# A change to a kernel

A Trainium2 kernel in raw Bass. Each change is traced through the code before it is run; then its result is given, and at the end why.

## The inputs

From the reference program:

~~~python
kernel_name = 'mk_recurrent_d1_jaxref_r4_871e61'
~~~

The reference program's inputs, by name, type and shape:

~~~text
L0_attn_x: float32 [4, 2048, 256]
L0_attn_Wq: float32 [256, 256]
L0_attn_bq: float32 [256]
L0_attn_lnq_g: float32 [256]
L0_attn_lnq_b: float32 [256]
L0_attn_Wk: float32 [256, 256]
L0_attn_bk: float32 [256]
L0_attn_lnk_g: float32 [256]
L0_attn_lnk_b: float32 [256]
L0_attn_Wv: float32 [256, 256]
L0_attn_bv: float32 [256]
L0_attn_lnv_g: float32 [256]
L0_attn_lnv_b: float32 [256]
L0_attn_Wphi_q: float32 [256, 256]
L0_attn_bphi_q: float32 [256]
L0_attn_Wphi_k: float32 [256, 256]
L0_attn_bphi_k: float32 [256]
L0_attn_lna_g: float32 [256]
L0_attn_lna_b: float32 [256]
L0_attn_W1: float32 [256, 1024]
L0_attn_b1: float32 [1024]
L0_attn_W2: float32 [1024, 256]
L0_attn_b2: float32 [256]
L0_attn_gamma: float32 []
L0_attn_conv_w: float32 [256, 16, 5]
L0_attn_conv_b: float32 [256]
L0_ffn_ln1_weight: float32 [256]
L0_ffn_ln1_bias: float32 [256]
L0_ffn_ln2_weight: float32 [256]
L0_ffn_ln2_bias: float32 [256]
L0_ffn_qkv_weight: float32 [384, 256]
L0_ffn_proj_weight: float32 [256, 256]
L0_ffn_router_weight: float32 [16, 256]
L0_ffn_moe_w1: float32 [16, 512, 256]
L0_ffn_moe_w2: float32 [16, 256, 512]
~~~

## The kernel

This version passes the check below. Parts that the changes do not touch are left out, as marked.

~~~python
from contextlib import ExitStack
import concourse.bass as bass
from concourse import mybir
F32 = mybir.dt.float32
F32R = mybir.dt.float32r
BF16 = mybir.dt.bfloat16
I32 = mybir.dt.int32
U32 = mybir.dt.uint32
ALU = mybir.AluOpType
ACT = mybir.ActivationFunctionType
AX_X = mybir.AxisListType.X
P = 128
S, NB, E = 4, 2048, 256
HALVES = E // P
T = S * NB
TILES = T // P
BT = NB // P
H, D = 16, 16
KVH, REP = 4, 4
QKV = E + 2 * KVH * D
MLP = 1024
NX, FFN = 16, 512
# ... lines 23 to 25 left out
EPS = 1e-5
# ... lines 27 to 29 left out
class Step:
    def __init__(self, half, odd):
        self.half, self.odd, self.n = half, odd, half * 2 + odd
    def back(self, lag):
        turn = self.odd - lag
        return Step(self.half + turn // 2, turn % 2)
def turns(eng, count, lag, body, reach):
    lead = (reach + 1) // 2
    for t in range(2 * lead):
        body(Step(t // 2, t % 2))
    with eng.Fori(lead, count // 2) as half:
        body(Step(half, 0))
        body(Step(half, 1))
    for t in range(count, count + lag):
        body(Step(t // 2, t % 2))
def exists(step, count):
    return not isinstance(step.n, int) or 0 <= step.n < count
def later(step, k):
    return not isinstance(step.n, int) or step.n >= k
def hold(eng, sem, value, passed):
    eng.wait_ge(sem, value)
    if not isinstance(value, int):
        eng.sem_inc(passed, 1)
class Chain:
    def __init__(self, eng, sem, base=0, passed=None):
        self.eng, self.sem, self.base, self.passed, self.done = eng, sem, base, passed, 0
    def __call__(self, ins, held=None):
        ins.then_inc(self.sem, 1)
        self.done += 1
        value = self.base + self.done
        if self.passed or held:
            hold(self.eng, self.sem, value, self.passed or held)
        else:
            self.eng.wait_ge(self.sem, value)
    def also(self, ins):
        ins.then_inc(self.sem, 1)
        self.done += 1
# ... lines 67 to 75 left out
        mm = pe.matmul(dst, lo, mhi, start=False, stop=end)
    return mm
def build(nc, a, out):
    nc.disable_value_cache = True
    ctx = ExitStack()
    with ctx:
        def sb(name, shape, dt=F32, into=ctx):
            return into.enter_context(nc.sbuf_tensor(name, shape, dt))
# ... lines 84 to 91 stand in the diff
        buf_d = nc.dram_tensor("buf_d", (SLOTS, E), F32).ap()
        h2_d = nc.dram_tensor("h2_d", (SLOTS + P, E), F32).ap()
        ident = sb("ident", [P, P])
# ... lines 95 to 100 left out
        neg_half = sb("neg_half", [P, 4])
        ln1w, ln1b = sb("ln1w", [P, HALVES]), sb("ln1b", [P, HALVES])
        ln2w, ln2b = sb("ln2w", [P, HALVES]), sb("ln2b", [P, HALVES])
# ... lines 104 to 119 left out
        front_only = ExitStack()
        tri = sb("tri", [P, P], BF16, into=front_only)
        ones_b = sb("ones_b", [P, P], BF16, into=front_only)
# ... lines 123 to 131 stand in the diff
        zero_row, zero_fill = sem("zero_row"), sem("zero_fill")
        with ExitStack() as own:
# ... lines 134 to 138 left out
            brow_hi = sb("brow_hi", [1, ROWS], F32R, own)
# ... lines 140 to 146 stand in the diff
                sem("sums_made"), sem("rows_split"), sem("row_two"))
# ... lines 148 to 153 stand in the diff
                def _(pool):
                    pool.memset(wconv[:], 0.0).then_inc(conv_blank, 1)
# ... lines 156 to 163 stand in the diff
                    step(pool.memset(one_col[:], 1.0))
                    step(pool.affine_select(out=ident[:], in_=ident[:], compare_op=ALU.is_equal, fill=0.0,
# ... lines 166 to 194 left out
                @block.sync
# ... lines 196 to 202 stand in the diff
                    load(wphi[:, 0], a["Wphi_q"].rearrange("(j p) n -> p j n", p=P))
                    load(wphi[:, 1], a["Wphi_k"].rearrange("(j p) n -> p j n", p=P))
                    load(w1[:], a["W1"].rearrange("(j p) n -> p j n", p=P))
# ... lines 206 to 214 left out
                    for g in range(H):
                        c = D * (g % 8)
                        sp.dma_start(wconv[c:c + D, g // 8, :, c:c + D], a["conv_t"][g]).then_inc(conv_in, 16)
# ... lines 218 to 226 left out
                def _(act):
                    def load(dst, name):
                        with nc.allow_non_contiguous_dma(reason="vectors down the partitions"):
                            act.dma_start(dst, col(a[name])).then_inc(loaded, 16)
                    for dst, name in ((ln1w[:], "ln1_weight"), (ln1b[:], "ln1_bias"), (ln2w[:], "ln2_weight"),
# ... lines 232 to 234 left out
                                      (b1c[:], "b1")):
# ... lines 236 to 241 stand in the diff
                    act.wait_ge(sums_made, 1)
                    for j in range(HALVES):
                        step(act.activation(w1[:, j], w1[:, j], ACT.Copy, scale=lna[:, 0, j:j + 1]))
# ... lines 245 to 255 stand in the diff
                                      start=j == 0, stop=j == 1)
                    for j in range(HALVES):
                        pe.matmul(bank[3][0:1, 0:E], lnk[:, 1, j:j + 1], wphi[:, 1, j], start=j == 0, stop=j == 1)
                    for n in range(MLP // P):
                        for j in range(HALVES):
# ... lines 261 to 266 stand in the diff
                    dve.wait_ge(loaded, 16 * LOADS)
                    dve.wait_ge(router_in, 16)
                    dve.wait_ge(masks_made, 1)
# ... lines 270 to 275 stand in the diff
                    step(dve.tensor_tensor(phiq_bias[:], bank[2][:, 0:HALVES], bphi[:, 0], ALU.add))
                    step(dve.tensor_tensor(brow[:, ROW_PHIK:ROW_PHIK + E], bank[3][0:1, 0:E], extra[:, 0:E], ALU.add))
                    step(dve.tensor_tensor(b1c[:], bank[4][:, 0:MLP // P], b1c[:], ALU.add))
# ... lines 279 to 287 stand in the diff
                    dve.wait_ge(wa_high, 1)
                    dve.tensor_tensor(wa_s[1][:], wa[:], wa_s[0][:], ALU.subtract).then_inc(wa_high, 1)
                    dve.wait_ge(act_step, 4)
# ... lines 291 to 305 stand in the diff
            score = sb("score", [P, S, H, S], F32, own)
            shifted = sb("shifted", [P, S, H, S], F32, own)
            prob = sb("prob", [P, S, H, S], F32, own)
            top = sb("top", [P, S * H], F32, own)
            total = sb("total", [P, S * H], F32, own)
            attt = sb("attt", [P, HALVES, S * P], F32, own)
            after = [sb(f"after{p}", [P, S, E], F32, own) for p in range(2)]
            stats2 = sb("stats2", [P, S, 6], F32, own)
# ... lines 314 to 320 stand in the diff
            xn1_made = sem("xn1_made")
            xn_turned, xnt_made = sem("xn_turned"), sem("xnt_made")
            qkv_done, qkv_even, qkv_odd = sem("qkv_done"), sem("qkv_even"), sem("qkv_odd")
            mha_step, score_ready, exp_done, prob_made = sem("mha_step"), sem("score_ready"), sem("exp_done"), sem("prob_made")
# ... lines 325 to 335 stand in the diff
            def sums_of(s):
                return bank[6 + s // 2][:, s % 2 * E:(s % 2 + 1) * E]
            with nc.Block() as block:
                @block.sync
                def _(sp):
                    def turn(t):
                        if exists(t, BT):
                            if later(t, 2):
                                sp.wait_ge(xn_made, t.n * S - S)
                            sp.dma_start(x[t.odd][:], rows_of(a["x"], t)).then_inc(x_in[t.odd], 16)
# ... lines 346 to 348 left out
                        if exists(t, BT):
                            sp.wait_ge(after_made, t.n * 2 + 2)
                            sp.dma_start(rows_of(after_d, t), after[t.odd][:]).then_inc(after_out[t.odd], 16)
                            sp.wait_ge(ln2_made, t.n * S + S)
                            sp.dma_start(rows_of(ln2_d, t), ln2[t.odd][:]).then_inc(ln2_out[t.odd], 16)
# ... lines 354 to 356 left out
                    sp.wait_ge(zero_fill, 16 * NX)
                @block.gpsimd
                def _(pool):
                    def inverse_root(out_, var, eps, step, tmp):
                        step(pool.tensor_scalar(tmp, var, eps, None, ALU.add))
                        step(pool.tensor_tensor(out_, tmp, neg_half[:, 0:S], ALU.pow))
                    def turn(t0):
                        t = t0
# ... lines 365 to 379 stand in the diff
                            hold(pool, a_mv, t.n * S + S, pool_passed)
                            step = Chain(pool, a_norm, t.n * A_NORM, pool_passed)
# ... lines 382 to 458 stand in the diff
                            act.wait_ge(a_mv, t.n * S + S)
                            if later(t, 2):
                                act.wait_ge(after_out[t.odd], t.half * 16)
                            for k in range(2):
                                act.activation(after[t.odd][:, 2 * k:2 * k + 2].rearrange("p s e -> p (s e)"), bank[6 + k][:],
                                               ACT.Copy).then_inc(after_made, 1)
                        t = t0
                        if exists(t, BT):
                            keep_qkv(t, 2)
                        t = t0.back(2)
                        if exists(t, BT):
# ... lines 470 to 480 stand in the diff
                        for j in range(HALVES):
                            for s in range(S):
# ... lines 483 to 505 stand in the diff
                            if later(t, 1):
                                pe.wait_ge(attt_made, t.n * 2)
                            pe.wait_ge(weighed_made, t.n * 7 + 7)
                            for j in range(HALVES):
                                for i, (s, u) in enumerate(PAIRS):
                                    part = early[t.odd][:, i] if i < 3 else weighed[:, i - 3]
# ... lines 512 to 517 stand in the diff
                                    mm = pe.matmul(bank[6 + s // 2][:, s % 2 * E:(s % 2 + 1) * E], attt[:, j, s * P:(s + 1) * P],
# ... lines 519 to 559 stand in the diff
                    dve.wait_ge(masked_out, 1)
# ... lines 561 to 568 left out
                    def front_stats(t):
                        dve.wait_ge(x_in[t.odd], t.half * 16 + 16)
                        moments([x[t.odd][:, s] for s in range(S)], stats, mv[t.odd], x_stats, x_mv, t)
                    def residual(t):
                        dve.wait_ge(proj_done, t.n * 2 + 2)
# ... lines 574 to 580 stand in the diff
                        dve.wait_ge(qkv_odd, t.n * 2 + 2)
                        step = Chain(dve, mha_step, t.n * MHA)
                        if later(t, 1):
                            dve.wait_ge(mha_step, t.n * MHA)
                        for i, (s, u) in enumerate(PAIRS):
                            key = q[:, u, E:E + KVH * D].rearrange("p (g d) -> p g d", d=D).unsqueeze(2).to_broadcast((P, KVH, REP, D))
                            mul = dve.tensor_tensor(prod[:, i].rearrange("p (g r d) -> p g r d", r=REP, d=D),
                                                    q[:, s, 0:E].rearrange("p (g r d) -> p g r d", r=REP, d=D), key, ALU.mult)
                        step(mul)
                        return step
                    def scores(t, step):
                        for s in range(S):
                            first = PAIRS.index((s, 0))
                            red = dve.tensor_reduce(score[:, s, :, 0:s + 1].rearrange("p h u -> p u h"),
                                                    prod[:, first:first + s + 1].rearrange("p u (h d) -> p u h d", d=D), AX_X, ALU.add)
                        step(red)
                        step(dve.tensor_reduce(top[:], score[:].rearrange("p s h u -> p (s h) u"), AX_X, ALU.max))
                        dve.tensor_tensor(shifted[:].rearrange("p s h u -> p (s h) u"), score[:].rearrange("p s h u -> p (s h) u"),
                                          top[:].unsqueeze(2).to_broadcast((P, S * H, S)), ALU.subtract).then_inc(score_ready, 1)
                    def weigh(t, step):
                        dve.wait_ge(exp_done, t.n + 1)
                        flat = prob[:].rearrange("p s h u -> p (s h) u")
                        step(dve.tensor_reduce(total[:], flat, AX_X, ALU.add))
                        step(dve.reciprocal(total[:], total[:]))
                        dve.tensor_tensor(flat, flat, total[:].unsqueeze(2).to_broadcast((P, S * H, S)), ALU.mult).then_inc(prob_made, 1)
                        dve.wait_ge(prob_made, t.n + 1)
# ... lines 607 to 613 stand in the diff
                                prob[:, s, :, u].rearrange("p (g r) -> p g r", r=REP).unsqueeze(3).to_broadcast((P, KVH, REP, D)),
# ... lines 615 to 637 stand in the diff
            chosen = sb("chosen", [P, TILES, NX], BF16, own)
            counts = sb("counts", [TILES, NX], F32, own)
            before = sb("before", [TILES, TILES, NX], BF16, own)
# ... lines 641 to 655 left out
            with nc.Block() as block:
# ... lines 657 to 671 left out
                def _(act):
                    act.wait_ge(route_step, SHIFTED)
                    act.activation(odds[:], logit, ACT.Exp).then_inc(odds_made, 1)
                    act.wait_ge(route_step, SECOND + 1)
                    act.activation(second[:], second[:], ACT.Exp).then_inc(second_made, 1)
# ... lines 677 to 737 left out
            sem("conv_done"), sem("c_stats"), sem("c_mv"), sem("c_norm"), sem("an_made"), sem("res_step"))
# ... lines 739 to 745 stand in the diff
        F_CHUNKS = MLP // P
# ... lines 747 to 759 left out
        def attend(first, scatters):
# ... lines 761 to 763 left out
            with ExitStack() as mem:
# ... lines 765 to 847 left out
                with nc.Block() as block:
                    @block.sync
                    def _(sp):
# ... lines 851 to 857 left out
                        def load_tile(job):
                            p = job % 2
                            if job >= 2:
                                sp.wait_ge(scattered[p], 32 * (rounds(job) - 1))
                            sp.dma_start(lt[p][:], tile(ln2_d, job)).then_inc(lt_in[p], 16)
# ... lines 863 to 924 left out
                    def _(pool):
                        pool.memset(vn[:, :, :, P:P + 1].rearrange("p i j c -> p (i j) c"), 1.0).then_inc(vn_ones, 1)
                        def inverse_root(n, mv_, step):
                            width = n[0].shape[-1]
                            step.also(pool.tensor_scalar(n[3], mv_[0], -1.0, None, ALU.mult))
                            step(pool.tensor_scalar(n[2], mv_[1], EPS, None, ALU.add))
                            step(pool.tensor_tensor(n[0], n[2], neg_half[:, 0:width], ALU.pow))
                            step(pool.tensor_tensor(n[1], n[3], n[0], ALU.mult))
# ... lines 933 to 936 left out
                        def scatter(job):
                            p = job % 2
                            pool.wait_ge(lt_in[p], 16 * rounds(job))
                            for k in range(2):
                                pool.indirect_dma_start(buf_d, bass.IndirectOffsetOnAxis(to_row[:, job, k:k + 1], axis=0),
                                                        lt[p][:], None, bounds_check=SLOTS - 1,
                                                        oob_is_err=False).then_inc(scattered[p], 16)
# ... lines 944 to 992 left out
                    def _(act):
                        def silu(job):
                            act.wait_ge(job_mixed, job + 1)
                            act.activation(picked[job % RING][:, 1], picked[job % RING][:, 0], ACT.Tanh, scale=0.5).then_inc(job_silu, 1)
                        def norm_x(b, i):
# ... lines 998 to 1000 left out
                            act.activation(xnb[:, i], xa[g % 2][:, k], ACT.Identity,
                                           bias=xnorm[g % 2][:, 1, k:k + 1], scale=xnorm[g % 2][:, 0, k:k + 1]).then_inc(axn_made, 1)
# ... lines 1003 to 1006 left out
                        def first_loop(b, i):
                            if i < BT:
# ... lines 1009 to 1013 left out
                                act.activation(xtile[i % 2][0].rearrange("p j c -> p (j c)"), bank[X_BANK][:, 0:E], ACT.Copy).then_inc(xt_high, 1)
# ... lines 1015 to 1019 left out
                            if 0 <= k < BT:
# ... lines 1021 to 1026 left out
                                for r in range(3):
# ... lines 1028 to 1032 left out
                                    act.activation(dst, src, ACT.Identity, bias=n[:, 1, r:r + 1],
                                                   scale=n[:, 0, r:r + 1]).then_inc(qkvn_made, 1)
# ... lines 1035 to 1046 left out
                        def phi_q(b, g):
                            act.wait_ge(phiq_done, b * (2 * GROUPS) + 2 * g + 2)
                            for j in range(HALVES):
                                act.activation(tq[:, j, g * GROUP * P:(g + 1) * GROUP * P], bank[PHI_BANKS[g][j]][:], ACT.Tanh,
                                               bias=phiq_bias[:, j:j + 1]).then_inc(tq_made, 1)
# ... lines 1052 to 1621 left out
~~~

## The check

Each version is built for the chip and then run in the instruction-level simulator with its race detector on. The run must end, and the outputs must be finite and agree with the reference within bounds. A version can fail by a data race, a semaphore race, a deadlock, NaN or inf, wrong values, a read of memory that it has not written, or a refusal by the build. The simulator fills memory that was never written with NaN and refuses most reads of bytes that still belong to an earlier tile.

## Change 1, to the kernel above

~~~diff
--- before.py
+++ after.py
@@ -84,8 +84,7 @@
         def sem(name):
             return ctx.enter_context(nc.semaphore(name))
         bank = [ctx.enter_context(nc.psum_tensor(f"bank{i}", [P, 512], F32)) for i in range(8)]
-        dve_passed, pool_passed, pe_passed, sp_passed, act_passed = (
-            sem("dve_passed"), sem("pool_passed"), sem("pe_passed"), sem("sp_passed"), sem("act_passed"))
+        dve_passed, pool_passed = sem("dve_passed"), sem("pool_passed")
         ln2_d = nc.dram_tensor("ln2_d", (T, E), F32).ap()
         after_d = nc.dram_tensor("after_d", (T, E), F32).ap()
         s_d = nc.dram_tensor("s_d", (T, E), F32).ap()
@@ -123,9 +122,10 @@
         earlier = sb("earlier", [TILES, TILES], BF16, into=front_only)
         rank_e = sb("rank_e", [P, NX], into=front_only)
         one_col = sb("one_col", [P, 1], into=front_only)
-        wqkv = sb("wqkv", [P, HALVES, QKV], into=front_only)
+        wqkv = sb("wqkv", [P, HALVES, QKV + NX], into=front_only)
         wproj = sb("wproj", [P, HALVES, E], into=front_only)
-        wrouter = sb("wrouter", [P, HALVES, P], into=front_only)
+        wrouter = sb("wrouter", [P, HALVES, NX], into=front_only)
+        wproj_router = sb("wproj_router", [P, HALVES, NX], into=front_only)
         router_bias = sb("router_bias", [P, NX], into=front_only)
         logits = sb("logits", [P, S, BT, NX], into=front_only)
         zeros = sb("zeros", [P, CAP // P, E], into=front_only)
@@ -140,7 +140,8 @@
             extra = sb("extra", [1, 4 * E], F32, own)
             gamma = sb("gamma", [P, 1], F32, own)
             ones_f = sb("ones_f", [P, P], F32, own)
-            bcast = sb("bcast", [P, 2, HALVES, P], F32, own)
+            bcast = sb("bcast", [P, 3, HALVES, P], F32, own)
+            wproj_t = sb("wproj_t", [P, HALVES, E], F32, own)
             masks_made, loaded, pool_step = sem("masks_made"), sem("loaded"), sem("pool_step")
             conv_blank, conv_in = sem("conv_blank"), sem("conv_in")
             sums_made, rows_split, row_two = (
@@ -148,6 +149,8 @@
             act_step, w1_split, wa_high = sem("act_step"), sem("w1_split"), sem("wa_high")
             zeroed, phi_zero, router_in = sem("zeroed"), sem("phi_zero"), sem("router_in")
             setup_step, rows_blank = sem("setup_step"), sem("rows_blank")
+            wproj_turned, wproj_t_made, router_middled, wproj_routed = (
+                sem("wproj_turned"), sem("wproj_t_made"), sem("router_middled"), sem("wproj_routed"))
             LOADS = 33
             with nc.Block() as block:
                 @block.gpsimd
@@ -156,8 +159,7 @@
                     pool.memset(brow2[:].bitcast(F32), 0.0).then_inc(rows_blank, 1)
                     pool.memset(zeros[:], 0.0).then_inc(zeroed, 1)
                     step = Chain(pool, pool_step)
-                    step(pool.memset(wrouter[:], 0.0))
-                    pool.dma_start(wrouter[:, :, 0:NX], a["router_t"].rearrange("(j p) n -> p j n", p=P)).then_inc(router_in, 16)
+                    pool.dma_start(wrouter[:], a["router_t"].rearrange("(j p) n -> p j n", p=P)).then_inc(router_in, 16)
                     for t in (ident, diag, headmask, headmask_t, tri, earlier, ones_f, ones_b):
                         step(pool.memset(t[:], 1.0))
                     step(pool.memset(neg_half[:], -0.5))
@@ -196,7 +198,7 @@
                 def _(sp):
                     def load(dst, src):
                         sp.dma_start(dst, src).then_inc(loaded, 16)
-                    load(wqkv[:], a["qkv_t"].rearrange("(j p) n -> p j n", p=P))
+                    load(wqkv[:, :, 0:QKV], a["qkv_t"].rearrange("(j p) n -> p j n", p=P))
                     load(wproj[:], a["proj_t"].rearrange("(j p) n -> p j n", p=P))
                     for i, name in enumerate(("Wq", "Wk", "Wv")):
                         load(wa[:, :, i * E:(i + 1) * E], a[name].rearrange("(j p) n -> p j n", p=P))
@@ -236,6 +238,8 @@
                         load(dst, name)
                     act.wait_ge(loaded, 16 * LOADS)
                     act.activation(phik_zero[:], bphi[:, 1], ACT.Tanh).then_inc(phi_zero, 1)
+                    act.wait_ge(wproj_turned, 1)
+                    act.activation(wproj_t[:].rearrange("p c m -> p (c m)"), bank[5][:], ACT.Copy).then_inc(wproj_t_made, 1)
                     step = Chain(act, act_step)
                     step(act.activation(w2_s[0][:], w2[:], ACT.Copy))
                     act.activation(wa_s[0][:], wa[:], ACT.Copy).then_inc(wa_high, 1)
@@ -245,11 +249,16 @@
                     step(act.activation(w1_s[0][:], w1[:], ACT.Copy))
                 @block.tensor
                 def _(pe):
-                    pe.wait_ge(setup_step, 5)
+                    pe.wait_ge(setup_step, 7)
+                    for c in range(HALVES):
+                        for m in range(HALVES):
+                            mm = pe.transpose(bank[5][:, c * E + m * P:c * E + (m + 1) * P], wproj[:, m, c * P:(c + 1) * P], ident[:])
+                    mm.then_inc(wproj_turned, 1)
                     for j in range(HALVES):
-                        pe.matmul(bank[0][:, 0:QKV], bcast[:, 0, j], wqkv[:, j], start=j == 0, stop=j == 1)
-                    for j in range(HALVES):
-                        pe.matmul(bank[1][:, 0:P], bcast[:, 1, j], wrouter[:, j], start=j == 0, stop=j == 1)
+                        pe.matmul(bank[0][:, 0:QKV], bcast[:, 0, j], wqkv[:, j, 0:QKV], start=j == 0, stop=j == 1)
+                    for k in range(2):
+                        for j in range(HALVES):
+                            pe.matmul(bank[1][:, k * NX:(k + 1) * NX], bcast[:, 1 + k, j], wrouter[:, j], start=j == 0, stop=j == 1)
                     for n in range(HALVES):
                         for j in range(HALVES):
                             pe.matmul(bank[2][:, n:n + 1], wphi[:, 0, j, n * P:(n + 1) * P], lnq[:, 1, j:j + 1],
@@ -261,6 +270,13 @@
                             last = pe.matmul(bank[4][:, n:n + 1], w1[:, j, n * P:(n + 1) * P], lna[:, 1, j:j + 1],
                                              start=j == 0, stop=j == 1)
                     last.then_inc(sums_made, 1)
+                    pe.wait_ge(wproj_t_made, 1)
+                    pe.wait_ge(router_middled, HALVES)
+                    for m in range(HALVES):
+                        for c in range(HALVES):
+                            mm = pe.matmul(bank[6][:, m * NX:(m + 1) * NX], wproj_t[:, c, m * P:(m + 1) * P], wqkv[:, c, QKV:QKV + NX],
+                                           start=c == 0, stop=c == 1)
+                    mm.then_inc(wproj_routed, 1)
                 @block.vector
                 def _(dve):
                     step = Chain(dve, setup_step)
@@ -270,6 +286,7 @@
                     for j in range(HALVES):
                         step(dve.tensor_scalar(bcast[:, 0, j], ones_f[:], ln1b[:, j:j + 1], ln1w[:, j:j + 1], ALU.mult, ALU.subtract))
                         step(dve.tensor_scalar(bcast[:, 1, j], ones_f[:], ln2b[:, j:j + 1], None, ALU.mult))
+                        step(dve.tensor_scalar(bcast[:, 2, j], ones_f[:], ln2w[:, j:j + 1], None, ALU.mult))
                     step(dve.tensor_copy(one_rows[:], ones_f[:]))
                     dve.wait_ge(sums_made, 1)
                     step(dve.tensor_copy(router_bias[:], bank[1][:, 0:NX]))
@@ -279,9 +296,11 @@
                     step(dve.tensor_scalar(brow[:, ROW_CONV:ROW_CONV + E], extra[:, E:2 * E], gamma[0:1, 0:1], None, ALU.mult))
                     step(dve.tensor_tensor(brow[:, ROW_OUT:ROW_OUT + E], extra[:, 2 * E:3 * E], extra[:, 3 * E:4 * E], ALU.add))
                     for j in range(HALVES):
-                        for w, g in ((wqkv, ln1w), (wrouter, ln2w)):
-                            step(dve.tensor_scalar(w[:, j], w[:, j], g[:, j:j + 1], None, ALU.mult))
-                        step(dve.scalar_tensor_tensor(wqkv[:, j], bank[0][:, 0:QKV], 1.0 / E, wqkv[:, j], ALU.mult, ALU.add))
+                        step(dve.tensor_scalar(wrouter[:, j], wrouter[:, j], ln2w[:, j:j + 1], None, ALU.mult))
+                        dve.scalar_tensor_tensor(wqkv[:, j, QKV:QKV + NX], bank[1][:, NX:2 * NX], -1.0 / E, wrouter[:, j],
+                                                 ALU.mult, ALU.add).then_inc(router_middled, 1)
+                        step(dve.tensor_scalar(wqkv[:, j, 0:QKV], wqkv[:, j, 0:QKV], ln1w[:, j:j + 1], None, ALU.mult))
+                        step(dve.scalar_tensor_tensor(wqkv[:, j, 0:QKV], bank[0][:, 0:QKV], 1.0 / E, wqkv[:, j, 0:QKV], ALU.mult, ALU.add))
                     dve.tensor_copy(brow_hi[:], brow[:]).then_inc(rows_split, 1)
                     dve.wait_ge(rows_split, 1)
                     dve.tensor_tensor(brow_lo[:], brow[:], brow_hi[:], ALU.subtract).then_inc(rows_split, 1)
@@ -291,15 +310,17 @@
                     dve.tensor_tensor(w1_s[1][:], w1[:], w1_s[0][:], ALU.subtract).then_inc(w1_split, 1)
                     dve.wait_ge(phi_zero, 1)
                     step(dve.tensor_scalar(phik_zero[:], phik_zero[:], 1.0, None, ALU.add))
+                    dve.wait_ge(wproj_routed, 1)
+                    step(dve.tensor_copy(wproj_router[:].rearrange("p m n -> p (m n)"), bank[6][:, 0:HALVES * NX]))
         with ExitStack() as own:
             x = [sb(f"x{p}", [P, S, E], F32, own) for p in range(2)]
             xn = [sb(f"xn{p}", [P, S, E], F32, own) for p in range(2)]
             stats = sb("stats", [P, S, 6], F32, own)
             mv = [sb(f"mv{p}", [P, S, 2], F32, own) for p in range(2)]
-            norm = [sb(f"norm{p}", [P, 8, S], F32, own) for p in range(2)]
+            norm = [sb(f"norm{p}", [P, 10, S], F32, own) for p in range(2)]
             xn1 = sb("xn_twice", [P, S, E], F32, own)
             xnt = sb("xnt", [P, HALVES, S * P], F32, own)
-            qkv = [sb(f"qkv{p}", [P, S, QKV], F32, own) for p in range(2)]
+            qkv = [sb(f"qkv{p}", [P, S, QKV + NX], F32, own) for p in range(2)]
             prod = sb("prod", [P, 10, E], F32, own)
             weighed = sb("weighed", [P, 7, E], F32, own)
             early = [sb(f"early{p}", [P, 3, E], F32, own) for p in range(2)]
@@ -314,7 +335,9 @@
             mv2 = [sb(f"mv2{p}", [P, S, 2], F32, own) for p in range(2)]
             norm2 = [sb(f"norm2{p}", [P, 4, S], F32, own) for p in range(2)]
             ln2 = [sb(f"ln2{p}", [P, S, E], F32, own) for p in range(2)]
-            ln2t = sb("ln2t", [P, HALVES, S * P], F32, own)
+            own_logit = [sb(f"own_logit{p}", [P, S, NX], F32, own) for p in range(2)]
+            att_logit = sb("att_logit", [P, S, NX], F32, own)
+            both_logit = sb("both_logit", [P, S, NX], F32, own)
             PAIRS = [(s, t) for s in range(S) for t in range(s + 1)]
             x_in = [sem("x_in0"), sem("x_in1")]
             x_stats, x_mv, x_norm, xn_made = sem("x_stats"), sem("x_mv"), sem("x_norm"), sem("xn_made")
@@ -325,11 +348,11 @@
             weighed_made = sem("weighed_made")
             att_turned, attt_made, proj_done, after_made = sem("att_turned"), sem("attt_made"), sem("proj_done"), sem("after_made")
             a_stats, a_mv, a_norm, ln2_made = sem("a_stats"), sem("a_mv"), sem("a_norm"), sem("ln2_made")
-            ln2_turned, ln2t_made, router_done = sem("ln2_turned"), sem("ln2t_made"), sem("router_done")
-            xn_used, logit_made = sem("xn_used"), sem("logit_made")
+            own_logit_made, att_logit_made, router_done = sem("own_logit_made"), sem("att_logit_made"), sem("router_done")
+            xn_used, logit_step = sem("xn_used"), sem("logit_step")
             ln2_out, after_out = [sem("ln2_out0"), sem("ln2_out1")], [sem("after_out0"), sem("after_out1")]
             masked_out = sem("masked_out")
-            X_NORM, A_NORM = 8, 4
+            X_NORM, A_NORM, LOGIT = 10, 4, 2
             MHA = 6
             def rows_of(dram, step):
                 return dram.rearrange("(s b p) e -> p b s e", s=S, p=P)[:, bass.ds(step.n, 1)].rearrange("p b s e -> p (b s) e")
@@ -365,15 +388,33 @@
                         if exists(t, BT):
                             mean, var = mv[t.odd][:, :, 0], mv[t.odd][:, :, 1]
                             n = norm[t.odd]
+                            if later(t, 2):
+                                pool.wait_ge(own_logit_made, t.n - 1)
+                                pool.wait_ge(xn_made, t.n * S - S)
                             hold(pool, x_mv, t.n * S + S, pool_passed)
                             step = Chain(pool, x_norm, t.n * X_NORM, pool_passed)
-                            inverse_root(n[:, 0], var, EPS, step, n[:, 3])
-                            step(pool.tensor_tensor(n[:, 4], mean, n[:, 0], ALU.mult))
-                            step(pool.tensor_scalar(n[:, 1], n[:, 4], -1.0, None, ALU.mult))
-                            step(pool.tensor_tensor(n[:, 5], n[:, 0], n[:, 0], ALU.mult))
-                            step(pool.tensor_tensor(n[:, 6], n[:, 5], var, ALU.mult))
-                            inverse_root(n[:, 2], n[:, 6], EPS, step, n[:, 7])
+                            step(pool.tensor_scalar(n[:, 4], var, 1.0 + EPS, EPS * EPS, ALU.mult, ALU.add))
+                            step(pool.tensor_tensor(n[:, 2], n[:, 4], neg_half[:, 0:S], ALU.pow))
+                            step(pool.tensor_scalar(n[:, 5], mean, -1.0, None, ALU.mult))
+                            step(pool.tensor_tensor(n[:, 6], n[:, 5], n[:, 2], ALU.mult))
+                            step(pool.tensor_scalar(n[:, 3], n[:, 6], 1.0, None, ALU.add))
+                            inverse_root(n[:, 0], var, EPS, step, n[:, 7])
+                            step(pool.tensor_tensor(n[:, 1], n[:, 5], n[:, 0], ALU.mult))
+                            step(pool.tensor_tensor(n[:, 8], n[:, 4], n[:, 2], ALU.mult))
+                            step(pool.tensor_tensor(n[:, 9], n[:, 8], n[:, 0], ALU.mult))
                         t = t0.back(2)
+                        if exists(t, BT):
+                            pool.wait_ge(prob_made, t.n + 1)
+                            if later(t, 1):
+                                pool.wait_ge(att_turned, t.n * 2)
+                            for i, (s, u) in enumerate(PAIRS[3:]):
+                                value = qkv[t.odd][:, u, E + KVH * D:QKV].rearrange("p (g d) -> p g d", d=D)
+                                pool.tensor_tensor(
+                                    weighed[:, i].rearrange("p (g r d) -> p g r d", r=REP, d=D),
+                                    value.unsqueeze(2).to_broadcast((P, KVH, REP, D)),
+                                    prob[:, s, :, u].rearrange("p (g r) -> p g r", r=REP).unsqueeze(3).to_broadcast((P, KVH, REP, D)),
+                                    ALU.mult).then_inc(weighed_made, 1)
+                        t = t0.back(3)
                         if exists(t, BT):
                             mean, var = mv2[t.odd][:, :, 0], mv2[t.odd][:, :, 1]
                             n = norm2[t.odd]
@@ -382,77 +423,70 @@
                             inverse_root(n[:, 0], var, EPS, step, n[:, 2])
                             step(pool.tensor_tensor(n[:, 3], mean, n[:, 0], ALU.mult))
                             step(pool.tensor_scalar(n[:, 1], n[:, 3], -1.0, None, ALU.mult))
-                        t = t0.back(1)
-                        if exists(t, BT):
-                            pool.wait_ge(prob_made, t.n + 1)
-                            if later(t, 1):
-                                pool.wait_ge(att_turned, t.n * 2)
-                            for i, (s, u) in enumerate(PAIRS[3:]):
-                                value = qkv[t.odd][:, u, E + KVH * D:].rearrange("p (g d) -> p g d", d=D)
-                                pool.tensor_tensor(
-                                    weighed[:, i].rearrange("p (g r d) -> p g r d", r=REP, d=D),
-                                    value.unsqueeze(2).to_broadcast((P, KVH, REP, D)),
-                                    prob[:, s, :, u].rearrange("p (g r) -> p g r", r=REP).unsqueeze(3).to_broadcast((P, KVH, REP, D)),
-                                    ALU.mult).then_inc(weighed_made, 1)
-                    turns(pool, BT, 2, turn, 4)
+                            hold(pool, att_logit_made, t.n + 1, pool_passed)
+                            hold(pool, own_logit_made, t.n + 1, pool_passed)
+                            step = Chain(pool, logit_step, t.n * LOGIT, pool_passed)
+                            step(pool.tensor_tensor(both_logit[:], own_logit[t.odd][:], att_logit[:], ALU.add))
+                            step(pool.tensor_tensor(logits[:, :, bass.ds(t.n, 1), :].rearrange("p s b n -> p (s b) n"), both_logit[:],
+                                                    n[:, 0].unsqueeze(2).to_broadcast((P, S, NX)), ALU.mult))
+                        t = t0.back(2)
+                        if exists(t, BT):
+                            pool.wait_ge(x_norm, t.n * X_NORM + X_NORM)
+                            pool.tensor_tensor(own_logit[t.odd][:], qkv[t.odd][:, :, QKV:QKV + NX],
+                                               norm[t.odd][:, 9].unsqueeze(2).to_broadcast((P, S, NX)), ALU.mult).then_inc(own_logit_made, 1)
+                    turns(pool, BT, 3, turn, 5)
                 @block.scalar
                 def _(act):
                     def keep_qkv(t, s):
                         act.wait_ge(qkv_done, t.n * S + s + 1)
-                        act.activation(qkv[t.odd][:, s], bank[5 - s % 2][:, 0:QKV], ACT.Copy).then_inc(qkv_even, 1)
+                        act.activation(qkv[t.odd][:, s], bank[5 - s % 2][:, 0:QKV + NX], ACT.Copy).then_inc(qkv_even, 1)
                     def turn(t0):
-                        t = t0.back(3)
-                        if exists(t, BT):
-                            act.wait_ge(ln2_turned, t.n + 1)
+                        t = t0
+                        if exists(t, BT):
+                            act.wait_ge(x_norm, t.n * X_NORM + X_NORM)
+                            if later(t, 1):
+                                act.wait_ge(xn_turned, t.n)
+                            for s in range(S):
+                                act.activation(xn1[:, s], x[t.odd][:, s], ACT.Identity,
+                                               bias=norm[t.odd][:, 3, s:s + 1], scale=norm[t.odd][:, 2, s:s + 1]).then_inc(xn1_made, 1)
+                        t = t0.back(2)
+                        if exists(t, BT):
                             if later(t, 1):
                                 act.wait_ge(router_done, t.n)
-                            for j in range(HALVES):
-                                act.activation(ln2t[:, j], bank[j][:], ACT.Copy).then_inc(ln2t_made, 1)
-                        t = t0.back(2)
-                        if exists(t, BT):
-                            if later(t, 1):
-                                act.wait_ge(proj_done, t.n * 2)
                             for j in range(HALVES):
                                 act.wait_ge(att_turned, t.n * 2 + j + 1)
                                 act.activation(attt[:, j], bank[2 + j][:], ACT.Copy).then_inc(attt_made, 1)
                         t = t0
                         if exists(t, BT):
-                            act.wait_ge(x_norm, t.n * X_NORM + 4)
+                            act.wait_ge(xn_turned, t.n + 1)
+                            if later(t, 1):
+                                act.wait_ge(qkv_done, t.n * S)
+                            for j in range(HALVES):
+                                act.activation(xnt[:, j], bank[j][:], ACT.Copy).then_inc(xnt_made, 1)
+                        t = t0.back(1)
+                        if exists(t, BT):
+                            act.wait_ge(score_ready, t.n + 1)
+                            if later(t, 1):
+                                act.wait_ge(weighed_made, t.n * 7)
+                            act.activation(prob[:], shifted[:], ACT.Exp, scale=float(D) ** -0.5).then_inc(exp_done, 1)
+                        t = t0
+                        if exists(t, BT):
                             if later(t, 2):
                                 act.wait_ge(xn_used, t.n - 1)
                             for s in range(S):
                                 act.activation(xn[t.odd][:, s], x[t.odd][:, s], ACT.Identity,
                                                bias=norm[t.odd][:, 1, s:s + 1], scale=norm[t.odd][:, 0, s:s + 1]).then_inc(xn_made, 1)
-                            act.wait_ge(x_norm, t.n * X_NORM + X_NORM)
-                            act.wait_ge(xn_made, t.n * S + S)
+                        t = t0.back(2)
+                        if exists(t, BT):
+                            act.wait_ge(router_done, t.n + 1)
                             if later(t, 1):
-                                act.wait_ge(xn_turned, t.n)
-                            for s in range(S):
-                                act.activation(xn1[:, s], xn[t.odd][:, s], ACT.Identity, bias=one_col[:, 0:1],
-                                               scale=norm[t.odd][:, 2, s:s + 1]).then_inc(xn1_made, 1)
-                        t = t0.back(1)
-                        if exists(t, BT):
-                            act.wait_ge(score_ready, t.n + 1)
-                            if later(t, 1):
-                                act.wait_ge(weighed_made, t.n * 7)
-                            act.activation(prob[:], shifted[:], ACT.Exp, scale=float(D) ** -0.5).then_inc(exp_done, 1)
-                        t = t0
-                        if exists(t, BT):
-                            act.wait_ge(xn_turned, t.n + 1)
-                            if later(t, 1):
-                                act.wait_ge(qkv_done, t.n * S)
-                            for j in range(HALVES):
-                                act.activation(xnt[:, j], bank[j][:], ACT.Copy).then_inc(xnt_made, 1)
-                        t = t0.back(3)
-                        if exists(t, BT):
-                            act.wait_ge(router_done, t.n + 1)
-                            act.activation(logits[:, :, bass.ds(t.n, 1), :].rearrange("p s b n -> p (s b) n"),
-                                           bank[4][:].rearrange("p (s n) -> p s n", s=S)[:, :, 0:NX], ACT.Copy).then_inc(logit_made, 1)
+                                act.wait_ge(logit_step, t.n * LOGIT)
+                            act.activation(att_logit[:].rearrange("p s n -> p (s n)"), bank[4][:, 0:S * NX], ACT.Copy).then_inc(att_logit_made, 1)
                         t = t0
                         if exists(t, BT):
                             if later(t, 2):
                                 act.wait_ge(mha_step, t.n * MHA - MHA)
-                                act.wait_ge(weighed_made, t.n * 7 - 7)
+                                act.wait_ge(own_logit_made, t.n - 1)
                             keep_qkv(t, 0)
                         t = t0.back(2)
                         if exists(t, BT):
@@ -470,11 +504,10 @@
                             act.wait_ge(a_norm, t.n * A_NORM + A_NORM)
                             if later(t, 2):
                                 act.wait_ge(ln2_out[t.odd], t.half * 16)
-                                act.wait_ge(ln2_turned, t.n - 1)
                             for s in range(S):
                                 act.activation(ln2[t.odd][:, s], sums_of(s), ACT.Identity,
                                                bias=norm2[t.odd][:, 1, s:s + 1], scale=norm2[t.odd][:, 0, s:s + 1]).then_inc(ln2_made, 1)
-                    turns(act, BT, 3, turn, 5)
+                    turns(act, BT, 2, turn, 4)
                 @block.tensor
                 def _(pe):
                     def turned(src, banks, done):
@@ -483,23 +516,6 @@
                                 last = pe.transpose(banks[j][:, s * P:(s + 1) * P], src[:, s, j * P:(j + 1) * P], ident[:])
                         last.then_inc(done, 1)
                     def turn(t0):
-                        t = t0.back(2)
-                        if exists(t, BT):
-                            pe.wait_ge(xn_made, t.n * S + S)
-                            if later(t, 1):
-                                pe.wait_ge(ln2_made, t.n * S)
-                            for k in range(2):
-                                mm = pe.matmul(bank[6 + k][:], ident[:], xn[t.odd][:, 2 * k:2 * k + 2].rearrange("p s e -> p (s e)"),
-                                               start=True, stop=False)
-                            mm.then_inc(xn_used, 1)
-                        t = t0.back(3)
-                        if exists(t, BT):
-                            pe.wait_ge(ln2_made, t.n * S + S)
-                            if exists(t.back(-2), BT):
-                                pe.wait_ge(xnt_made, t.back(-2).n * 2 + 2)
-                            else:
-                                pe.wait_ge(xnt_made, BT * 2)
-                            turned(ln2[t.odd], bank[0:2], ln2_turned)
                         t = t0.back(2)
                         if exists(t, BT):
                             pe.wait_ge(mha_step, t.n * MHA + MHA)
@@ -512,6 +528,21 @@
                                     last = pe.matmul(bank[2 + j][:, s * P:(s + 1) * P], part[:, j * P:(j + 1) * P], ident[:],
                                                      start=u == 0, stop=u == s)
                                 last.then_inc(att_turned, 1)
+                            pe.wait_ge(xn_made, t.n * S + S)
+                            if later(t, 1):
+                                pe.wait_ge(ln2_made, t.n * S)
+                            for k in range(2):
+                                mm = pe.matmul(bank[6 + k][:], ident[:], xn[t.odd][:, 2 * k:2 * k + 2].rearrange("p s e -> p (s e)"),
+                                               start=True, stop=False)
+                            mm.then_inc(xn_used, 1)
+                        t = t0
+                        if exists(t, BT):
+                            pe.wait_ge(xn1_made, t.n * S + S)
+                            if later(t, 1):
+                                pe.wait_ge(xnt_made, t.n * 2)
+                            turned(xn1, bank[0:2], xn_turned)
+                        t = t0.back(2)
+                        if exists(t, BT):
                             for j in range(HALVES):
                                 pe.wait_ge(attt_made, t.n * 2 + j + 1)
                                 for s in range(S):
@@ -519,41 +550,28 @@
                                                    wproj[:, j], start=False, stop=s % 2 == 1 and j == 1)
                                     if s % 2 and j:
                                         mm.then_inc(proj_done, 1)
-                        t = t0
-                        if exists(t, BT):
-                            pe.wait_ge(xn1_made, t.n * S + S)
-                            if later(t, 3):
-                                pe.wait_ge(ln2t_made, t.n * 2 - 4)
+                            if exists(t.back(-1), BT):
+                                pe.wait_ge(qkv_odd, t.back(-1).n * 2 + 2)
                             if later(t, 1):
-                                pe.wait_ge(xnt_made, t.n * 2)
-                            turned(xn1, bank[0:2], xn_turned)
-                        t = t0.back(3)
-                        if exists(t, BT):
-                            pe.wait_ge(ln2t_made, t.n * 2 + 2)
-                            if exists(t.back(-2), BT):
-                                pe.wait_ge(qkv_odd, t.back(-2).n * 2 + 2)
-                            else:
-                                pe.wait_ge(qkv_odd, BT * 2)
-                            if later(t, 1):
-                                pe.wait_ge(logit_made, t.n)
+                                pe.wait_ge(att_logit_made, t.n)
                             for s in range(S):
                                 for j in range(HALVES):
-                                    mm = pe.matmul(bank[4][:, s * P:(s + 1) * P], ln2t[:, j, s * P:(s + 1) * P], wrouter[:, j],
+                                    mm = pe.matmul(bank[4][:, s * NX:(s + 1) * NX], attt[:, j, s * P:(s + 1) * P], wproj_router[:, j],
                                                    start=j == 0, stop=j == 1)
                             mm.then_inc(router_done, 1)
                         t = t0
                         if exists(t, BT):
                             pe.wait_ge(xnt_made, t.n * 2 + 2)
                             for s in range(S):
-                                if s == 1 and later(t, 3):
-                                    pe.wait_ge(logit_made, t.n - 2)
+                                if s == 1 and later(t, 2):
+                                    pe.wait_ge(att_logit_made, t.n - 1)
                                 if s >= 2 or later(t, 1):
                                     pe.wait_ge(qkv_odd if s % 2 else qkv_even, t.n * 2 + s // 2)
                                 for j in range(HALVES):
-                                    mm = pe.matmul(bank[5 - s % 2][:, 0:QKV], xnt[:, j, s * P:(s + 1) * P], wqkv[:, j],
+                                    mm = pe.matmul(bank[5 - s % 2][:, 0:QKV + NX], xnt[:, j, s * P:(s + 1) * P], wqkv[:, j],
                                                    start=j == 0, stop=j == 1)
                                 mm.then_inc(qkv_done, 1)
-                    turns(pe, BT, 3, turn, 5)
+                    turns(pe, BT, 2, turn, 4)
                 @block.vector
                 def _(dve):
                     dve.memset(score[:], -1e30).then_inc(masked_out, 1)
@@ -574,7 +592,7 @@
                         moments([sums_of(s) for s in range(S)], stats2, mv2[t.odd], a_stats, a_mv, t)
                     def keep_qkv(t, s):
                         dve.wait_ge(qkv_done, t.n * S + s + 1)
-                        dve.tensor_copy(qkv[t.odd][:, s], bank[5 - s % 2][:, 0:QKV]).then_inc(qkv_odd, 1)
+                        dve.tensor_copy(qkv[t.odd][:, s], bank[5 - s % 2][:, 0:QKV + NX]).then_inc(qkv_odd, 1)
                     def products(t):
                         q = qkv[t.odd]
                         dve.wait_ge(qkv_even, t.n * 2 + 2)
@@ -607,7 +625,7 @@
                         if later(t, 2):
                             dve.wait_ge(att_turned, t.n * 2 - 2)
                         for i, (s, u) in enumerate(PAIRS[:3]):
-                            value = qkv[t.odd][:, u, E + KVH * D:].rearrange("p (g d) -> p g d", d=D)
+                            value = qkv[t.odd][:, u, E + KVH * D:QKV].rearrange("p (g d) -> p g d", d=D)
                             mul = dve.tensor_tensor(
                                 early[t.odd][:, i].rearrange("p (g r d) -> p g r d", r=REP, d=D),
                                 value.unsqueeze(2).to_broadcast((P, KVH, REP, D)),
@@ -615,23 +633,24 @@
                                 ALU.mult)
                         step(mul)
                     def turn(t0):
+                        t = t0.back(2)
+                        if exists(t, BT):
+                            keep_qkv(t, 3)
+                            mha = products(t)
+                            scores(t, mha)
                         if exists(t0, BT):
                             front_stats(t0)
-                        if exists(t0.back(1), BT):
-                            keep_qkv(t0.back(1), 3)
-                        if exists(t0.back(1), BT):
-                            mha = products(t0.back(1))
-                        if exists(t0.back(1), BT):
-                            scores(t0.back(1), mha)
-                        if exists(t0.back(2), BT):
-                            residual(t0.back(2))
-                        if exists(t0.back(1), BT):
-                            weigh(t0.back(1), mha)
+                        if exists(t, BT):
+                            weigh(t, mha)
                             assert mha.done == MHA, mha.done
-                        if exists(t0, BT):
-                            if later(t0, 2):
-                                dve.wait_ge(weighed_made, t0.n * 7 - 7)
-                            keep_qkv(t0, 1)
+                        if exists(t0.back(3), BT):
+                            residual(t0.back(3))
+                        t = t0.back(1)
+                        if exists(t, BT):
+                            if later(t, 2):
+                                dve.wait_ge(weighed_made, t.n * 7 - 7)
+                                dve.wait_ge(own_logit_made, t.n - 1)
+                            keep_qkv(t, 1)
                     turns(dve, BT, 3, turn, 5)
         with ExitStack() as own:
             hot = [sb(f"hot{k}", [P, TILES, NX], F32, own) for k in range(2)]
@@ -739,7 +758,7 @@
         an_turned, ant_made, up_done, gel_made, down_done, s_made = (
             sem("an_turned"), sem("ant_made"), sem("up_done"), sem("gel_made"), sem("down_done"), sem("s_made"))
         s_out = [sem("s_out0"), sem("s_out1")]
-        lt_in, scattered, where_made = [sem("lt_in0"), sem("lt_in1")], [sem("scattered0"), sem("scattered1")], sem("where_made")
+        lt_in, scattered = [sem("lt_in0"), sem("lt_in1")], [sem("scattered0"), sem("scattered1")]
         ant_high, gel_split = sem("ant_high"), sem("gel_split")
         vn_ones = sem("vn_ones")
         ends_zero = sem("ends_zero")
~~~

### Trace

1. Hunks in order.
- Three `*_passed` semaphores go, leaving `dve_passed` and `pool_passed`.
- `wqkv` grows by NX=16 columns, `wrouter` shrinks to 16, and `wproj_router` is new.
- `bcast` gets a third plane; `wproj_t` and four setup semaphores are new.
- Pool setup drops the `wrouter` memset. The SP load goes to `wqkv[:, :, 0:QKV]`.
- ACT setup copies bank 5 to `wproj_t`. PE setup waits 7, transposes `wproj`, puts two router sums in bank 1, and puts a product in bank 6. DVE setup scales the router, writes the 16 new columns, and copies bank 6 out.
- Front block: `norm` has 10 rows, `qkv` is wider, `ln2t` is replaced by `own_logit`, `att_logit` and `both_logit`, with new semaphores. X_NORM is 10 and LOGIT is 2.
- The Pool turn is rewritten with lags 0, 2, 3, 2. The ACT, PE and DVE turns are reordered, with DVE's attention at lag 2 and its residual at lag 3.
- `where_made` is removed.

2. Setup count. Does `pe.wait_ge(setup_step, 7)` cover all it reads? For each j of 2, DVE steps `bcast` planes 0, 1 and 2, making 6, then `one_rows` makes 7. DVE first waits `loaded`, `router_in` and `masks_made`, so `wproj`, `wrouter` and `ident` are in place. The next DVE wait, `sums_made`, is met by PE after this point. The count agrees.

3. Setup bank 5. Four transposes fill columns 0 to 511 (c*256+m*128), exactly one bank of 2 KiB. ACT reads after `wproj_turned` reaches 1, and the increment is attached to the last transpose; the Trainium skill (TensorE) states matmuls complete in program order. ACT's wait depends only on PE and PE's only on DVE's first seven steps, so no cycle arises there. `wproj_t_made` then releases PE.

4. Setup bank 1 and bank 6. In bank 1, group k=0 takes columns 0:16 and finishes before k=1 opens columns 16:32. The later clearing of written bits touches no data, so the first sum survives. DVE reads after `sums_made`, attached to a later matmul. The 16 router columns of `wqkv` are written by DVE with `router_middled` reaching HALVES=2, which PE waits for. Each reads `wrouter[:, j]` after the chained multiply. DVE copies bank 6 after `wproj_routed`. Operands are fp32, and Pool touches no PSUM.

5. Space: `wrouter` falls from 1024 to 128 bytes per partition, `wqkv` and `wproj_router` add 128 each, and setup adds 1024 and 2048. In the front block 4096 bytes of `ln2t` go; two `own_logit` add 512, the other two logits 512, `qkv` 512 and `norm` 64. Growth is small, so no total is formed.

6. Norm indices and math. Pool chains 10 steps: rows 4, 2, 5, 6, 3, then `inverse_root` with two steps (7, 0), then 1, 8, 9. The total 10 equals X_NORM. Row 2 is ((var)(1+EPS)+EPS²)^-0.5, and row 3 is 1 - mean*row 2, the composite of the two normalizations. Rows 8 and 9 give sqrt(row 4)*row 0, undoing that scale for the residual's logits. The values are consistent.

7. Pool order. The turn for T now runs: norm(T), weighed(T-2), norm2 and logits(T-3), own_logit(T-2). The first block opens with
`if later(t, 2): pool.wait_ge(own_logit_made, t.n - 1)`.
The question is which instruction supplies that count. The only increment is on
`pool.tensor_tensor(own_logit[t.odd][:], ... ALU.mult).then_inc(own_logit_made, 1)`,
which sits under the last `t = t0.back(2)` of the same Pool turn.

8. First trips by hand, `turns(pool, BT, 3, turn, 5)`, lead = 3, so turns 0 to 5 are unrolled.
- Turn 0: t.n=0, `later` false, norm(0) can run. `Step(0,0).back(2)` is n=-2 and does not exist, so no increment.
- Turn 1: t.n=1, `later` false, norm(1) can run. back(2) is n=-1, no increment.
- Turn 2: t.n=2, `later(t, 2)` true. The wait asks `own_logit_made` >= 1, and the count is 0. The instruction that would make it 1 is own_logit of tile 0, back(2) of turn 2, placed after this wait on the same Pool stream.

9. Could another engine or a reordering lift it? ACT, PE and DVE only wait on `own_logit_made` (`act.wait_ge(own_logit_made, t.n - 1)` and the DVE one), and no other `.then_inc(own_logit_made` is printed in the front block. The semaphore was created for this block. A wait holds Pool's own stream, and nothing reorders Pool instructions past it; the Trainium skill calls the GpSimdE queue strict FIFO. A middle turn T=8 would ask 7, while turns up to 7 supply tiles 0 to 5, or 6; every turn is one short. BT is 16, so turn 2 is always reached.

10. Spread of the stop. Without norm(2), `x_norm` stays at 20 and ACT's turn 2, waiting `x_norm` >= 30, stands. DVE turn 2 can finish statistics of tile 2 and then waits `exp_done`; exp(0) runs in ACT turn 1, so DVE goes further but eventually waits on `qkv_done` of tile 2. PE stands at `xn1_made` for tile 2. None of them feeds Pool's wait.

11. Is there an earlier failure in turns 0 and 1? `qkv` is read by Pool only in turn 2 or later. Bank 0 and 1 reuse for tile 1 waits `xnt_made` >= 2. Bank 5 is shared by s=0 and s=2 with `qkv_even` waits, bank 4 by s=1 and s=3 with `qkv_odd`. The `s == 1` wait on `att_logit_made` starts at tile 2. These accesses are ordered.

12. Other places, briefly. DVE residual(T-2) now comes in turn T+1 after `front_stats(T+1)`. Whether SP has loaded tile T+1 before it blocks on `after_made` depends on the store lag in the lines left out, so nothing is concluded. Logits wait on both halves through `hold`, and `both_logit` is guarded by Pool's own chain.

13. Weighing. Setup closes on its printed waits. The Pool wait at turn 2 needs an increment that the same in-order stream issues later, certain on every schedule and before any output. The forecast is a hang in the front block.

Verdict before the run: it deadlocks (chance of passing: 3 in 100).

### Result

The version deadlocked.

~~~text
DeadlockException: Deadlock detected!
simulate(): machine quiescent with 46 timeline(s) still parked — deadlock:
  core 0 I-1355: parked on SemWait { wait: SyncWait { sync_type: semaphore, id: 128, ant_name: Some("x_norm"), wait_mode: sem_ge_imm, wait_value: Some(30), wait_reg: None }, receive_overhead_ns: 4 }
  core 0 I-1847: parked on SemWait { wait: SyncWait { sync_type: semaphore, id: 140, ant_name: Some("weighed_made"), wait_mode: sem_ge_imm, wait_value: Some(7), wait_reg: None }, receive_overhead_ns: 29 }
  core 0 I-2572: parked on SemWait { wait: SyncWait { sync_type: semaphore, id: 138, ant_name: Some("exp_done"), wait_mode: sem_ge_imm, wait_value: Some(2), wait_reg: None }, receive_overhead_ns: 7 }
[cut]
~~~

## Trying a fix

Steps 7 to 9 found it. With Pool held in turn 2, `x_norm` stops below the 30 that ACT wants; PE wants `weighed_made` 7 for tile 0 and DVE `exp_done` 2. The repair must issue own_logit(T-2) before norm(T), with its own waits for `qkv`.

~~~diff
--- before.py
+++ after.py
@@ -386,4 +386,12 @@
                     def turn(t0):
                         t = t0
+                        t = t0.back(2)
+                        if exists(t, BT):
+                            pool.wait_ge(qkv_even, t.n * 2 + 2)
+                            pool.wait_ge(qkv_odd, t.n * 2 + 2)
+                            pool.wait_ge(x_norm, t.n * X_NORM + X_NORM)
+                            pool.tensor_tensor(own_logit[t.odd][:], qkv[t.odd][:, :, QKV:QKV + NX],
+                                               norm[t.odd][:, 9].unsqueeze(2).to_broadcast((P, S, NX)), ALU.mult).then_inc(own_logit_made, 1)
+                        t = t0
                         if exists(t, BT):
                             mean, var = mv[t.odd][:, :, 0], mv[t.odd][:, :, 1]
@@ -430,9 +438,4 @@
                             step(pool.tensor_tensor(logits[:, :, bass.ds(t.n, 1), :].rearrange("p s b n -> p (s b) n"), both_logit[:],
                                                     n[:, 0].unsqueeze(2).to_broadcast((P, S, NX)), ALU.mult))
-                        t = t0.back(2)
-                        if exists(t, BT):
-                            pool.wait_ge(x_norm, t.n * X_NORM + X_NORM)
-                            pool.tensor_tensor(own_logit[t.odd][:], qkv[t.odd][:, :, QKV:QKV + NX],
-                                               norm[t.odd][:, 9].unsqueeze(2).to_broadcast((P, S, NX)), ALU.mult).then_inc(own_logit_made, 1)
                     turns(pool, BT, 3, turn, 5)
                 @block.scalar
~~~

Row 9 is read before norm(T) overwrites it, and the wait for T-1 is met by an earlier instruction. DVE keeps the last `qkv` slice of T-2 before `front_stats(T)`, so the new waits close no cycle. ACT's `keep_qkv` no longer gets weighed(T-2) through `own_logit_made`, but its earlier exp(T-1) waits `weighed_made` for that tile. A second fault behind the first, in the left-out lines or in values, is the main risk. Chance of passing: 82 in 100.

The patched version passed the check.

The pass confirms that the order of `own_logit` and norm was the fault and that no second one lay behind it in the simulator; the patched version was not run on a chip. The patch cures the fault and keeps the change whole. It gives up only the late place of that product: Pool now computes it ahead of norm(T). Moving the norm block below `own_logit` is another place; it was not tried.

## Why change 1 failed

An in-order stream cannot pass a wait whose only missing increment it issues later; this follows from the code. Before the change Pool's norm block opened on `hold(pool, x_mv, ...)`, which DVE supplies, and no Pool instruction outside that block read `norm`, so the block did not open on an increment of Pool's own. A chip would hang too: the Trainium skill's page on debugging hangs lists unsatisfiable semaphore waits as a cause (not run).

The trace in hindsight. Steps 7 to 9 decided it, and their argument holds. One detail of step 9 is false: PE has no wait on `own_logit_made` in the printed code. Only ACT, DVE and Pool wait on it, which changes nothing in the argument.

Step 10 is false twice. "PE stands at `xn1_made` for tile 2": PE's turn 2 begins with tile 0 and parks earlier, on `weighed_made` >= 7. DVE "eventually waits on `qkv_done` of tile 2": in turn 3 it handles tile 1 and parks on `exp_done` >= 2. Its `x_norm` target of 30 matches the message; the count of 20 follows from two tiles of ten steps, and the message does not print it.

Step 12 rested on left-out SP lines and concluded nothing; the patched version, with the same DVE order, passes, so no block arises there in the simulator.

To carry over. When a software-pipelined turn gains a wait on the engine that alone makes the awaited increment, compare the wait's value with the count that engine has issued before that point, at the first turn where the wait is active.
